# A change to a kernel

A Trainium2 kernel in raw Bass. Each change is traced through the code before it is run; then its result is given, and at the end why.

## The inputs

The reference program's inputs, by name, type and shape:

~~~text
L0_attn_x: float32 [1, 2048, 128]
L0_attn_w_down_q: float32 [64, 128]
L0_attn_w_down_kv: float32 [64, 128]
L0_attn_w_up_q: float32 [1024, 64]
L0_attn_w_up_k: float32 [1024, 64]
L0_attn_w_up_v: float32 [1024, 64]
L0_attn_w_out: float32 [128, 1024]
L0_attn_ln_scale: float32 [128]
L0_attn_ln_bias: float32 [128]
L0_ffn_Wg: float32 [16, 128]
L0_ffn_W1: float32 [16, 128, 128]
L0_ffn_b1: float32 [16, 128]
L0_ffn_W2: float32 [16, 128, 128]
L0_ffn_b2: float32 [16, 128]
L0_ffn_W3: float32 [16, 128, 128]
L0_ffn_b3: float32 [16, 128]
L1_attn_W_dkv: float32 [128, 32]
L1_attn_W_uk: float32 [32, 512]
L1_attn_W_uv: float32 [32, 512]
L1_attn_W_dq: float32 [128, 64]
L1_attn_W_uq: float32 [64, 512]
L1_attn_W_qr: float32 [64, 256]
L1_attn_W_kr: float32 [128, 32]
L1_attn_W_out: float32 [512, 128]
L1_attn_idx_wq: float32 [128, 256]
L1_attn_idx_wk: float32 [128, 64]
L1_attn_idx_w: float32 [4]
L1_attn_raw_delta: float32 [16]
L1_ffn_t_emb: float32 [4, 128]
L1_ffn_sw1: float32 [128, 256]
L1_ffn_sb1: float32 [256]
L1_ffn_sw3: float32 [128, 256]
L1_ffn_sb3: float32 [256]
L1_ffn_sw2: float32 [256, 128]
L1_ffn_sb2: float32 [128]
L1_ffn_w1: float32 [8, 128, 128]
L1_ffn_b1: float32 [8, 128]
L1_ffn_w2: float32 [8, 128, 128]
L1_ffn_b2: float32 [8, 128]
~~~

## The kernel

This version passes the check below. Parts that the changes do not touch are left out, as marked.

~~~python
import math
from contextlib import ExitStack
import numpy as np
import concourse.bass as bass
from concourse import mybir
F32 = mybir.dt.float32
F16 = mybir.dt.float16
BF16 = mybir.dt.bfloat16
U16 = mybir.dt.uint16
U32 = mybir.dt.uint32
ALU = mybir.AluOpType
ACT = mybir.ActivationFunctionType
AX = mybir.AxisListType
P = 128
T = 2048
NT = T // P
D = 128
CH = 512
NCH = T // CH
LN_EPS = 1e-5
# ... lines 21 to 23 left out
E0 = 16
# ... lines 25 to 28 left out
H1 = 8
DH1 = 64
CKV = 32
CQ = 64
ROPE1 = 32
HALF1 = ROPE1 // 2
NIDX = 4
KTS = 96
LW = 64
FAR = KTS - LW
SCALE1 = float((DH1 + ROPE1) ** -0.5)
E1 = 8
HS = 256
HR = 128
class Order:
    def __init__(self, eng, sem):
        self.eng, self.sem, self.n = eng, sem, 0
    def mark(self, ins):
        ins.then_inc(self.sem, 1)
        self.n += 1
    def wait(self):
        self.eng.wait_ge(self.sem, self.n)
# ... lines 51 to 53 left out
def inverse_root(dve, own, work, var_ready, std_ready, k):
    stats, mv, var, std, rec, t, rstd = work
    dve.wait_ge(std_ready, k + 1)
    own.link(dve.reciprocal(rec[:], std[:]))
    own.link(dve.tensor_tensor(t[:], rec[:], rec[:], ALU.mult))
    own.link(dve.tensor_tensor(t[:], t[:], var[:], ALU.mult))
    own.link(dve.tensor_scalar(t[:], t[:], -0.5, 1.5, ALU.mult, ALU.add))
    own.link(dve.tensor_tensor(rstd[:], rec[:], t[:], ALU.mult))
def layer_norm(dve, own, src, dst, work, var_ready, std_ready, k, normed=None):
    stats, mv, var, std, rec, t, rstd = work
    for i in range(NT):
        own.mark(dve.bn_stats(stats[:, i, :], src[:, i, :]))
    own.wait()
    for i in range(NT):
        own.mark(dve.bn_aggr(mv[:, i, :], stats[:, i, :]))
    own.wait()
    dve.tensor_scalar(var[:], mv[:, :, 1], LN_EPS, None, ALU.add).then_inc(var_ready, 1)
    inverse_root(dve, own, work, var_ready, std_ready, k)
    for i in range(NT):
        ins = dve.tensor_scalar(dst[:, i, :], src[:, i, :], mv[:, i, 0:1], rstd[:, i:i + 1], ALU.subtract, ALU.mult)
        if normed is None:
            own.mark(ins)
        elif i % 4 == 3:
            ins.then_inc(normed, 1)
    if normed is None:
        own.wait()
def norm_work(sb, tag):
    return (sb(f"stats{tag}", [P, NT, 6], F32), sb(f"mv{tag}", [P, NT, 2], F32),
            *(sb(f"{n}{tag}", [P, NT], F32) for n in ("var", "std", "rec", "newton", "rstd")))
def allocators(nc, ctx):
    return (lambda n, s, d: ctx.enter_context(nc.sbuf_tensor(n, s, d)),
            lambda n, s, d: ctx.enter_context(nc.psum_tensor(n, s, d)),
            lambda n: ctx.enter_context(nc.semaphore(n)))
# ... lines 87 to 91 left out
        sb, ps, sem = allocators(nc, ctx)
# ... lines 93 to 98 left out
        stats, mv, var, std, rec, t, rstd = norm_work(sb, "0")
# ... lines 100 to 103 left out
        bank = [ps(f"lat_bank{i}", [P, CH], F32) for i in range(4)]
# ... lines 105 to 223 left out
QT = CH // P
VW = 2 * DH0 + 1
LAG = 4
SLOTS = 5
WIDE = 3
# ... lines 229 to 259 left out
        sb, ps, sem = allocators(nc, ctx)
# ... lines 261 to 284 left out
        ident, ident16 = keep["ident"], keep["ident16"]
# ... lines 286 to 548 left out
        sb, _, sem = allocators(nc, ctx)
        keep = {"ident": ident, "ident16": sb("ident16", [P, P], F16)}
# ... lines 551 to 568 left out
def add_transposed(dve, pe, x, yT, ident, bank, turned, added):
# ... lines 570 to 577 left out
    def add():
        for c in range(NCH):
            dve.wait_ge(turned, c + 1)
            rows = x[:, 4 * c:4 * c + 4, :].rearrange("p t d -> p (t d)")
# ... lines 582 to 588 stand in the diff
        sb, ps, sem = allocators(nc, ctx)
        xn = sb("e0_xn", [P, NT, D], F32)
        xnT = sb("e0_xnT", [P, T], F32)
        wg = sb("wg", [P, E0], F32)
        b2 = sb("e0_b2", [E0, D], F32)
        iota = sb("iota", [P, E0], F32)
        s = sb("gate_s", [P, NT, E0], F32)
# ... lines 596 to 603 left out
        weT = sb("gate_wT", [E0, T], F32)
# ... lines 605 to 609 left out
        b13 = [sb(f"e0_b13{i}", [P, 2], F32) for i in range(RING0)]
        silu = [sb(f"e0_silu{i}", [P, CH], F32) for i in range(2)]
        hid = [sb(f"e0_hid{i}", [P, CH], F32) for i in range(2)]
        hid_hi = [sb(f"e0_hid_hi{i}", [P, CH], F16) for i in range(NCH)]
        hid_lo = [sb(f"e0_hid_lo{i}", [P, CH], F16) for i in range(NCH)]
        work = norm_work(sb, "1")
        bank = [ps(f"e0_bank{i}", [P, CH], F32) for i in range(2)]
        up = [ps(f"e0_up{i}", [P, CH], F32) for i in range(2)]
        gate = [ps(f"e0_gate{i}", [P, CH], F32) for i in range(2)]
        down = [ps(f"e0_down{i}", [P, 4, D], F32) for i in range(2)]
# ... lines 620 to 627 left out
        w_in = [sem(f"e0_w_in{i}") for i in range(RING0)]
        known = lambda n, below: isinstance(n, int) and n < below
# ... lines 630 to 638 left out
        with nc.Block() as block:
            @block.sync
            def _(sp):
# ... lines 642 to 649 left out
                def expert(e, m, ahead):
                    if not known(e, RING0):
                        sp.wait_ge(down_full, (e - RING0 + 1) * NCH)
                    load(e, m)
# ... lines 654 to 656 left out
                sp.wait_ge(early_in, EARLY_LOADS * 16)
            @block.scalar
            def _(act):
                act.wait_ge(var, 1)
                act.activation(work[3][:], work[2][:], ACT.Sqrt).then_inc(std, 1)
# ... lines 662 to 670 stand in the diff
                    act.activation(xn_hi[:, cols], xnT[:, cols], ACT.Copy).then_inc(xn_hi_ready, 1)
                def split(e, m):
                    act.wait_ge(w_in[m], (e - m) * (64 // RING0) + 64)
                    if not known(e, RING0):
                        act.wait_ge(down_full, (e - RING0 + 1) * NCH)
                    act.activation(w_hi[m][:], w[m][:], ACT.Copy).then_inc(w_hi_ready, 1)
                def high(n, c):
                    act.wait_ge(hid_ready, n + 1)
                    if not known(n, NCH):
                        act.wait_ge(down_full, n - NCH + 1)
                    act.activation(hid_hi[c][:], hid[c % 2][:], ACT.Copy).then_inc(hi_ready, 1)
# ... lines 682 to 689 stand in the diff
                        act.wait_ge(up_full, n + 1)
                        if not known(n, 2):
                            act.wait_ge(hid_ready, n - 1)
                        act.activation(silu[c % 2][:], up[c % 2][:], ACT.Silu, bias=b13[m][:, 0:1]
                                       ).then_inc(silu_ready, 1)
                        if not known(n, 1):
                            high(n - 1, (c - 1) % NCH)
                        if c == 1 and ahead:
# ... lines 698 to 703 stand in the diff
            def _(pool):
# ... lines 705 to 712 left out
                def expert(e, m, ahead):
                    for c in range(NCH):
                        n = e * NCH + c
                        pool.wait_ge(hi_ready, n + 1)
                        if not known(n, NCH):
                            pool.wait_ge(down_full, n - NCH + 1)
                        pool.tensor_tensor(hid_lo[c][:], hid[c % 2][:], hid_hi[c][:], ALU.subtract
                                           ).then_inc(lo_ready, 1)
                        if c == 1 and ahead:
                            split(e + 2, (m + 2) % RING0)
# ... lines 723 to 726 left out
            def _(dve):
# ... lines 728 to 738 left out
                def mark(mask, n, count):
                    places = iota[:, 0:n].unsqueeze(1).broadcast_to([P, NT, n])
                    for k in range(count):
                        own.link(dve.tensor_tensor(hit[:, :, 0:n] if k else mask, places,
# ... lines 743 to 800 stand in the diff
                        pe.wait_ge(xnT_ready, c - 1)
                    for j in range(4):
                        ins = pe.transpose(bank[c % 2][:, j * P:(j + 1) * P], xn[:, 4 * c + j, :], ident[:])
                    ins.then_inc(xnT_full, 1)
                pe.wait_ge(xnT_ready, NCH)
                pe.wait_ge(small_in, SMALL * 16)
                for t in range(NT):
# ... lines 808 to 829 stand in the diff
                        pe.wait_ge(down_added, n - 1)
                    for j in range(4):
                        tokens, out = slice(j * P, (j + 1) * P), down[c % 2][:, j, :]
# ... lines 833 to 835 left out
                    ins.then_inc(down_full, 1)
                def expert(e, m, ahead):
                    pe.wait_ge(w_lo_ready, e + 1)
# ... lines 839 to 846 stand in the diff
                            pe.matmul(out[:], w_hi[m][:, j, :], xn_hi[:, cols], start=True, stop=False)
                            pe.matmul(out[:], w_hi[m][:, j, :], xn_lo[:, cols], start=False, stop=False)
                            ins = pe.matmul(out[:], w_lo[m][:, j, :], xn_hi[:, cols], start=False, stop=True)
                        ins.then_inc(up_full, 1)
                        if not known(n, DOWN_LAG):
                            before = (c - DOWN_LAG) % NCH
                            put_down(n - DOWN_LAG, before, m if c >= DOWN_LAG else (m - 1) % RING0)
# ... lines 854 to 861 left out
GROUP = 16
NG = P // GROUP
# ... lines 864 to 869 left out
EARLY = 3
# ... lines 871 to 876 left out
def early_weights(early):
    used = 0
    def part(rows, *dims):
        nonlocal used
        ap = early[0:rows, used:used + math.prod(dims)]
        used += math.prod(dims)
        return ap if len(dims) == 1 else ap.rearrange("p (h c) -> p h c", h=dims[0])
    return (part(P, KW), part(P, P), part(P, NIDX * P), part(DH1, H1, CQ), part(DH1, H1, CKV), part(DH1, H1, CKV),
            part(DH1, H1, D), part(CQ, H1, ROPE1 + CKV), part(CQ, D))
EARLY_WEIGHTS = ("wkvr", "widxk", "widxq", "wuq", "wuk", "wuv", "a1_wo", "wqr", "wdqT")
EARLY_LOADS = len(EARLY_WEIGHTS)
def rotate(eng, own, dst, mu, cos, sin, turned, swapped):
# ... lines 889 to 893 left out
    own.wait()
    return eng.tensor_tensor(dst, turned, swapped, ALU.add)
def projections1(nc, dram, x, ident, keep):
# ... lines 897 to 908 stand in the diff
        xn = u[:].rearrange("p t h r -> p t (h r)")[:, :, 0:D]
        near_key = keep["far"][RING - 1][:, 0:NT, :]
# ... lines 911 to 917 stand in the diff
        flipped = sb("first_flipped", [P, FAR], U32)
        work = norm_work(sb, "2")
        bank = [ps(f"a1_bank{i}", [P, CH], F32) for i in range(4)]
# ... lines 921 to 923 left out
        far, placeT, place_ready, far_in, angle, angles_in, queries_ready, rows_ready, table_out = (
# ... lines 925 to 930 left out
        rows, QN, near, nout, qi, ki_hi, ki_lo = (
            keep[n] for n in ("rows", "queries", "near_keys", "nout", "qi", "ki_hi", "ki_lo"))
        loads = [(keep["idx_w"], "idx_w"), (keep["cap0"], "cap0"), (keep["cap"], "cap"), (cos_k, "cos_k"), (sin_k, "sin_k"),
# ... lines 934 to 945 left out
        after = {
            ("kv", 0): [("begin", 0)],
            ("qi", 3 * NCH): [("finish", 0)],
            ("xnT", 2): scores(0) + [("rank", 0)],
            ("xnT", 3): scores(1),
            ("kv", 1): [("begin", 1)],
# ... lines 952 to 966 left out
        with nc.Block() as block:
# ... lines 968 to 990 left out
            def _(act):
# ... lines 992 to 1006 left out
                def drain(n):
                    kind, i = jobs[n]
                    src = bank[n % 4]
                    kv = src[:].rearrange("p (t k) -> p t k", k=KW)
                    copies = {
                        "xnT": lambda: [(xnT[:, i * CH:(i + 1) * CH], src[:])],
                        "kv": lambda: [(rows[:, of_keys(i), 0:CKV], kv[:, :, 0:CKV]),
# ... lines 1014 to 1020 stand in the diff
                        "nout": lambda: [(nout[:, 4 * i:4 * i + 4, :],
                                          src[BESIDE, :].rearrange("c (h n) -> c h n", h=4))],
                        "near": lambda: [(near[:, P + i * CH:P + (i + 1) * CH], src[0:KW, :])],
# ... lines 1024 to 1142 left out
            def _(pe):
                def fill(n):
# ... lines 1145 to 1151 left out
                    mm = lambda out, lhsT, rhs: pe.matmul(out, lhsT, rhs, start=True, stop=True)
# ... lines 1153 to 1162 left out
                    elif kind == "wqq":
                        pe.wait_ge(keep["early_in"], EARLY_LOADS * 16)
                        for h in range(H1):
                            ins = mm(b[0:CQ, h * CKV:(h + 1) * CKV], wuq[:, h, :], wuk[:, h, :])
                    elif kind == "wall":
                        pe.wait_ge(free, free_no["wqq", 0])
# ... lines 1169 to 1175 stand in the diff
                    elif kind == "qi":
                        c = i % NCH
# ... lines 1178 to 1199 left out
                        if kind == "score":
                            first_score(*which)
# ... lines 1202 to 1207 stand in the diff
Q_SLOTS = (0, 3, 4, 7)
def index_schedule():
    slots = {}
    steps = []
    for n in range(EARLY, NT + 1):
        idx = [("idx", n, i) for i in range(len(index_chunks(n)) * NIDX)] if n < NT else []
        rank = [("rank", n - 1, i) for i in range(RANK_OPS)] if n > EARLY else []
# ... lines 1215 to 1217 left out
    total, done = sum(map(cost, steps)), 0
    slot, scored = 0, {}
    for w in steps:
        slot = max(slot, done * RANK_SLOTS // total)
# ... lines 1222 to 1228 left out
def selected_schedule(slot, ranking):
    j = slot - A_SLOT
    group = lambda kind, j: [(kind, j // NG, j % NG)] if 0 <= j < NT * NG else []
    before = [w[1:] for w in ranking.get(slot - 1, []) if w[0] == "idx"]
# ... lines 1233 to 1235 left out
    work = [("relu", *w) for w in before]
# ... lines 1237 to 1243 left out
    work += sums.get((j + 1) % NG, []) if 0 <= c < NT else []
    work += [("sum", *w) for w in before]
# ... lines 1246 to 1254 stand in the diff
    return [(t, i) for t in range(NT) for i in range(gathers(t))]
def landed(t, half):
# ... lines 1257 to 1261 left out
def selected_attention(nc, dram, x, ident, keep):
    with ExitStack() as ctx:
# ... lines 1264 to 1271 stand in the diff
        turned = sb("far_turned", [P, 16, ROPE1], F32)
        swapped = sb("far_swapped", [P, 16, ROPE1], F32)
# ... lines 1274 to 1282 left out
        idx = [ps(f"a1_idx{i}", [P, CH], F32) for i in range(2)]
# ... lines 1284 to 1288 left out
        mask_in, y_added, q_copied = (sem(n) for n in ("mask_in", "y_added", "q_copied"))
        sums_done = lambda n: n - (n + NIDX - 1) // NIDX
# ... lines 1291 to 1296 left out
        idx_no = {w: n + 1 for n, w in enumerate(w for w in schedule if w[0] == "idx")}
        rotations = [w for w in schedule if w[0] in ("keys", "spin")]
        with nc.Block() as block:
            @block.sync
            def _(sp):
# ... lines 1302 to 1306 left out
                for t in range(NT):
                    if t == 2:
                        sp.wait_ge(score_full, NG)
                        sp.dma_start(mask[:], dram["mask"]).then_inc(mask_in, 16)
                    sp.wait_ge(turn_free, free_no["q", t, 1])
# ... lines 1312 to 1317 stand in the diff
                    m = t % RING
                    if i == 0:
                        pool.wait_ge(place_ready, t + 1)
# ... lines 1321 to 1326 left out
            def _(act):
                def empty_turn(kind, t, i):
                    n = turn_no[kind, t, i]
                    src = turn[n % 2]
# ... lines 1331 to 1341 left out
                    elif kind == "p":
                        if t >= 1:
                            act.wait_ge(ctx_full, 2 * (t - 1) + i % 2 + 1)
# ... lines 1345 to 1353 stand in the diff
                        act.wait_ge(idx_full, n)
                        h, values = i % NIDX, index[t % 2][:, lo:hi]
                        if h and n > NIDX:
                            act.wait_ge(summed, sums_done(n - NIDX))
# ... lines 1358 to 1386 left out
            def _(dve):
# ... lines 1388 to 1412 left out
                def rotated_before(unit):
                    n = rotations.index(unit)
                    if n:
                        kind, t, i = rotations[n - 1]
                        if kind == "keys":
# ... lines 1418 to 1425 stand in the diff
                        h = i % NIDX
                        lo, hi = index_chunks(t)[i // NIDX]
# ... lines 1428 to 1473 left out
            def _(pe):
# ... lines 1475 to 1528 left out
                def sums(t, c):
# ... lines 1530 to 1538 left out
                    for i in range(16 * c, 16 * c + 16):
                        cols = slice((i % 4) * 32, (i % 4 + 1) * 32)
                        ins = pe.matmul(ctxp[:, (i % 16) * 32:(i % 16 + 1) * 32], far[t % RING][:, i % gathers(t), 0:CKV],
# ... lines 1542 to 1550 stand in the diff
                        sums(t, i)
                    elif kind == "idx":
# ... lines 1553 to 1557 left out
                        if n > 2:
                            pe.wait_ge(relu_ready, n - 2)
# ... lines 1560 to 1572 stand in the diff
            "near_keys": near_keys[0:KW, :],
            "nout": beside(0),
            "ctxT": beside(1),
            "qi": sb("qi", [P, NIDX, T], F16),
            "ki_hi": sb("ki_hi", [P, T], F16),
            "ki_lo": sb("ki_lo", [DH1, T], F16),
            "idx_w": sb("idx_w", [P, NIDX], F32),
            "cap0": sb("cap0", [P, KTS], F32),
            "cap": sb("cap", [P, P], F32),
            "mask": sb("mask", [P, NG, SC], U16),
            "unit": sb("unit", [P, P], U16),
            "cos_far": sb("cos_far", [P, ROPE1], F32),
            "sin_far": sb("sin_far", [P, ROPE1], F32),
            "far": [sb(f"far{i}", [P, 32, KW], F32) for i in range(RING)],
            "placeT": [sb(f"placeT{i}", [P, FAR], U32) for i in range(PLACES)],
            "far_in": [[sem(f"far_in{i}{half}") for half in range(2)] for i in range(RING)],
            "place_ready": sem("a1_place_ready"),
            "rows_ready": sem("rows_ready"),
            "table_out": [sem(f"table_out{i}") for i in range(2)],
            "angle": [sb(f"angle{i}", [P, 4, SPIN, ROPE1], F32) for i in range(2)],
            "angles_in": [sem(f"angles_in{i}") for i in range(2)],
            "queries_ready": sem("queries_ready"),
            "table": dram["key_table"],
        }
        projections1(nc, dram, x, ident, keep)
        selected_attention(nc, dram, x, ident, keep)
TOPK1 = 2
PRIME = 11
# ... lines 1601 to 1627 stand in the diff
        down = [ps(f"e1_down{i}", [P, CH], F32) for i in range(2)]
        (w_in, var, std, own_sem, normed, xnT_full, xnT_ready, up_full, act_ready, hid_ready, hid_used,
         down_read, y_ready, y_turned, out_ready, out_done) = (
             sem("e1_" + n) for n in (
# ... lines 1632 to 1639 stand in the diff
            @block.sync
            def _(sp):
                for dst, src in loads:
                    sp.dma_start(dst[:], dram[src]).then_inc(w_in, 16)
                rows = dram["out"].rearrange("(t p) d -> p t d", p=P)
                for c in range(NCH):
                    sp.wait_ge(out_ready, c + 1)
                    sp.dma_start(rows[:, 4 * c:4 * c + 4, :], x[:, 4 * c:4 * c + 4, :]).then_inc(out_done, 16)
                sp.wait_ge(out_done, NCH * 16)
            @block.scalar
# ... lines 1650 to 1660 stand in the diff
                    act.activation(silu[n % 2][:], up[n % 2][:], ACT.Silu, bias=sb13[:, 0, n % KS:n % KS + 1]
                                   ).then_inc(act_ready, 1)
                for i in range(ROUTED):
# ... lines 1664 to 1667 left out
                    act.activation(hid[n % 2][:, 0:CLASS], up[n % 2][:, 0:CLASS], ACT.Gelu, bias=b1[:, e:e + 1]
                                   ).then_inc(act_ready, 1)
# ... lines 1670 to 1681 stand in the diff
                    if n >= 2:
                        dve.wait_ge(hid_used, n - 1)
                    dve.scalar_tensor_tensor(hid[n % 2][:], gate[n % 2][:], sb13[:, 1, n % KS:n % KS + 1],
                                             silu[n % 2][:], ALU.add, ALU.mult).then_inc(hid_ready, 1)
# ... lines 1686 to 1689 left out
                for r in range(E1):
                    n = NCH + r
                    dve.wait_ge(hid_used, SHARED + (r + 1) * TOPK1)
                    own.link(dve.tensor_scalar(part[r % 2][:], down[n % 2][:, 0:CLASS], b2_sum[:, r:r + 1],
                                               0.5 / TOPK1, ALU.add, ALU.mult))
                    dve.tensor_tensor(yT[:, r:T:E1], yT[:, r:T:E1], part[r % 2][:], ALU.add).then_inc(down_read, 1)
# ... lines 1696 to 1710 stand in the diff
                    if n < SHARED:
                        if n >= 2:
                            pe.wait_ge(hid_ready, n - 1)
# ... lines 1714 to 1722 left out
                def fall(n):
# ... lines 1724 to 1734 left out
                    ins = pe.matmul(down[out % 2][:, 0:width], w, hid[n % 2][:, 0:width], start=(k == 0),
# ... lines 1736 to 1741 stand in the diff
                fall(SHARED + ROUTED - 1)
                pe.wait_ge(down_read, NCH + E1)
                add_transposed(None, pe, x, yT, ident, bank, y_turned, out_ready)()
def build(nc, dram):
    with ExitStack() as ctx:
        sb, _, sem = allocators(nc, ctx)
# ... lines 1748 to 1757 stand in the diff
    t = {"ident": np.eye(P, dtype=f32), "ident16": np.eye(P, dtype=np.float16)}
# ... lines 1759 to 1771 left out
        for part, table in zip(("cos_", "sin_"), turn(steps, scale)):
# ... lines 1773 to 1785 left out
    rest = (s > l - LW) & (s <= l)
    for name, keep in (("mask_first", [first, first_gathered]), ("mask", [rest, gathered])):
# ... lines 1788 to 1837 left out
def kernel(**inputs):
# ... lines 1839 to 1841 left out
    arrays, dram = {}, {}
    host = layouts({k: np.asarray(v) for k, v in inputs.items()})
    host.update(tables())
    for name, a in host.items():
        a = np.ascontiguousarray(a)
        arrays["in_" + name] = a
        dram[name] = nc.dram_tensor("in_" + name, a.shape, mybir.dt.from_np(a.dtype), kind="ExternalInput").ap()
    dram["out"] = nc.dram_tensor("out_0", (T, D), F32, kind="ExternalOutput").ap()
    dram["key_table"] = nc.dram_tensor("key_table", (T, KW), F32, kind="Internal").ap()
# ... lines 1851 to 1853 left out
~~~

## The check

Each version is built for the chip and then run in the instruction-level simulator with its race detector on. The run must end, and the outputs must be finite and agree with the reference within bounds. A version can fail by a data race, a semaphore race, a deadlock, NaN or inf, wrong values, a read of memory that it has not written, or a refusal by the build. The simulator fills memory that was never written with NaN and refuses most reads of bytes that still belong to an earlier tile.

## Change 1, to the kernel above

~~~diff
--- before.py
+++ after.py
@@ -582,7 +582,9 @@
             dve.tensor_tensor(rows, rows, bank[c % 2][:], ALU.add).then_inc(added, 1)
     return turn if dve is None else add
 RING0 = 4
-BIAS_AT = 2
+BIAS_AT = NCH
+TURNED_AT = 2
+WARM_LN, WARM_GATE = 6, 8
 DOWN_LAG = 3
 def layer0_experts(nc, dram, x, ident, early, early_in):
     with ExitStack() as ctx:
@@ -662,9 +664,6 @@
                 for c in range(NCH):
                     act.wait_ge(xnT_full, c + 1)
                     act.activation(xnT[:, c * CH:(c + 1) * CH], bank[c % 2][:], ACT.Copy).then_inc(xnT_ready, 1)
-                act.wait_ge(logits, 1)
-                act.activation(s[:].rearrange("p t e -> p (t e)"), bank[0][:, 0:NT * E0], ACT.Sigmoid
-                               ).then_inc(gated, 1)
                 for c in range(NCH):
                     cols = slice(c * CH, (c + 1) * CH)
                     act.wait_ge(xnT_ready, c + 1)
@@ -682,8 +681,9 @@
                 def expert(e, m, ahead):
                     for c in range(NCH):
                         n = e * NCH + c
-                        if known(n, BIAS_AT + 1) and n == BIAS_AT:
-                            for i in range(NCH):
+                        if known(n, BIAS_AT + TURNED_AT) and n >= BIAS_AT:
+                            for j in range(NCH // TURNED_AT):
+                                i = (n - BIAS_AT) * NCH // TURNED_AT + j
                                 act.wait_ge(weT_full, i + 1)
                                 act.activation(weT[:, i * CH:(i + 1) * CH], bank[i % 2][0:E0, :], ACT.Copy
                                                ).then_inc(weT_ready, 1)
@@ -698,6 +698,9 @@
                             split(e + 2, (m + 2) % RING0)
                 split(0, 0)
                 split(1, 1)
+                act.wait_ge(logits, 1)
+                act.activation(s[:].rearrange("p t e -> p (t e)"), bank[0][:, 0:NT * E0], ACT.Sigmoid
+                               ).then_inc(gated, 1)
                 every_expert(act, expert)
                 high(E0 * NCH - 1, NCH - 1)
             @block.gpsimd
@@ -743,58 +746,76 @@
                                                    atf[:, :, k:k + 1].broadcast_to([P, NT, n]), ALU.is_equal))
                         if k:
                             own.link(dve.tensor_tensor(mask, mask, hit[:, :, 0:n], ALU.add))
+                def add_bias(c):
+                    dve.wait_ge(bias_full, c + 1)
+                    dve.wait_ge(down_added, c + 1)
+                    rows = x[:, 4 * c:4 * c + 4, :].rearrange("p t d -> p (t d)")
+                    dve.tensor_tensor(rows, rows, bank[c % 2][:], ALU.add).then_inc(bias_added, 1)
+                def add_down(n, c, e):
+                    dve.wait_ge(down_full, n + 1)
+                    if not (isinstance(n, int) and n < NCH):
+                        dve.wait_ge(down_added, n - NCH + 1)
+                    if known(n, 2 * NCH) and n >= NCH:
+                        dve.wait_ge(bias_added, n - NCH + 1)
+                    for j in range(4):
+                        t = 4 * c + j
+                        ins = dve.scalar_tensor_tensor(x[:, t, :], down[c % 2][:, j, :], s[:, t, bass.ds(e, 1)],
+                                                       x[:, t, :], ALU.mult, ALU.add)
+                    ins.then_inc(down_added, 1)
+                def hidden(n, c, m):
+                    dve.wait_ge(silu_ready, n + 1)
+                    if not known(n, 2):
+                        dve.wait_ge(lo_ready, n - 1)
+                    dve.scalar_tensor_tensor(hid[c % 2][:], gate[c % 2][:], b13[m][:, 1:2], silu[c % 2][:],
+                                             ALU.add, ALU.mult).then_inc(hid_ready, 1)
+                def expert(e, m, ahead):
+                    dve.wait_ge(w_in[m], (e - m) * (64 // RING0) + 64)
+                    for c in range(NCH):
+                        n = e * NCH + c
+                        if known(n, NCH):
+                            continue
+                        if known(n, BIAS_AT + 1):
+                            dve.wait_ge(chosen_ready, 1)
+                            for i in range(NCH - DOWN_LAG):
+                                add_down(i, i, 0)
+                        hidden(n, c, m)
+                        add_down(n - DOWN_LAG, (c - DOWN_LAG) % NCH, e if c >= DOWN_LAG else e - 1)
+                        if known(n, BIAS_AT + TURNED_AT + NCH) and n >= BIAS_AT + TURNED_AT:
+                            add_bias(n - BIAS_AT - TURNED_AT)
+                dve.wait_ge(w_in[0], 64)
                 dve.wait_ge(small_in, SMALL * 16)
                 dve.wait_ge(gated, 1)
                 own.link(dve.tensor_reduce(best_of[:, :, 0:GROUPS0],
                                            s[:].rearrange("p t (g k) -> p t g k", g=GROUPS0), AX.X, ALU.max))
                 top8(best_of)
                 mark(gmask[:], GROUPS0, TOPG0)
+                hidden(0, 0, 0)
                 per_expert = gmask[:].unsqueeze(3).broadcast_to([P, NT, GROUPS0, E0 // GROUPS0])
                 own.link(dve.tensor_tensor(hit[:].rearrange("p t (g k) -> p t g k", g=GROUPS0),
                                            s[:].rearrange("p t (g k) -> p t g k", g=GROUPS0), per_expert, ALU.mult))
                 own.link(dve.tensor_scalar(gmask[:], gmask[:], -1.0, None, ALU.add))
                 own.link(dve.tensor_tensor(chosen[:].rearrange("p t (g k) -> p t g k", g=GROUPS0),
                                            hit[:].rearrange("p t (g k) -> p t g k", g=GROUPS0), per_expert, ALU.add))
+                hidden(1, 1, 0)
                 top8(chosen)
+                hidden(2, 2, 0)
                 mark(chosen[:], E0, TOPK0)
+                hidden(3, 3, 0)
                 own.link(dve.tensor_tensor(s[:], s[:], chosen[:], ALU.mult))
                 own.link(dve.tensor_reduce(total[:], s[:], AX.X, ALU.add))
                 own.link(dve.reciprocal(total[:], total[:]))
                 own.link(dve.tensor_tensor(s[:], s[:], total[:].unsqueeze(2).broadcast_to([P, NT, E0]), ALU.mult))
                 dve.tensor_scalar(s[:], s[:], ROUTE_SCALE, None, ALU.mult).then_inc(chosen_ready, 1)
-                def add_biases():
-                    for c in range(NCH):
-                        dve.wait_ge(bias_full, c + 1)
-                        rows = x[:, 4 * c:4 * c + 4, :].rearrange("p t d -> p (t d)")
-                        dve.tensor_tensor(rows, rows, bank[c % 2][:], ALU.add).then_inc(bias_added, 1)
-                    dve.wait_ge(bias_added, NCH)
-                def add_down(n, c, e):
-                    dve.wait_ge(down_full, n + 1)
-                    if not (isinstance(n, int) and n < NCH):
-                        dve.wait_ge(down_added, n - NCH + 1)
-                    for j in range(4):
-                        t = 4 * c + j
-                        ins = dve.scalar_tensor_tensor(x[:, t, :], down[c % 2][:, j, :], s[:, t, bass.ds(e, 1)],
-                                                       x[:, t, :], ALU.mult, ALU.add)
-                    ins.then_inc(down_added, 1)
-                def expert(e, m, ahead):
-                    dve.wait_ge(w_in[m], (e - m) * (64 // RING0) + 64)
-                    for c in range(NCH):
-                        n = e * NCH + c
-                        if known(n, BIAS_AT + 1) and n == BIAS_AT:
-                            add_biases()
-                        dve.wait_ge(silu_ready, n + 1)
-                        if not known(n, 2):
-                            dve.wait_ge(lo_ready, n - 1)
-                        dve.scalar_tensor_tensor(hid[c % 2][:], gate[c % 2][:], b13[m][:, 1:2], silu[c % 2][:],
-                                                 ALU.add, ALU.mult).then_inc(hid_ready, 1)
-                        if not known(n, DOWN_LAG):
-                            add_down(n - DOWN_LAG, (c - DOWN_LAG) % NCH, e if c >= DOWN_LAG else e - 1)
                 every_expert(dve, expert)
                 for c in range(NCH - DOWN_LAG, NCH):
                     add_down((E0 - 1) * NCH + c, c, E0 - 1)
             @block.tensor
             def _(pe):
+                def stay_warm(out, count):
+                    for _ in range(count):
+                        pe.matmul(out[:], ident[:], ident[:].unsqueeze(1).broadcast_to([P, CH // P, P]), start=True,
+                                  stop=True)
+                stay_warm(up[0], WARM_LN)
                 for c in range(NCH):
                     pe.wait_ge(normed, c + 1)
                     if c >= 2:
@@ -808,22 +829,24 @@
                     ins = pe.matmul(bank[0][:, t * E0:(t + 1) * E0], xnT[:, t * P:(t + 1) * P], wg[:], start=True,
                                     stop=True)
                 ins.then_inc(logits, 1)
-                def output_biases():
-                    pe.wait_ge(chosen_ready, 1)
-                    for c in range(NCH):
-                        if c >= 2:
-                            pe.wait_ge(weT_ready, c - 1)
-                        for j in range(4):
-                            ins = pe.transpose(bank[c % 2][0:E0, j * P:(j + 1) * P], s[:, 4 * c + j, :], ident[:])
-                        ins.then_inc(weT_full, 1)
+                def turn_gates(c):
+                    if c == 0:
+                        pe.wait_ge(gated, 1)
+                        stay_warm(bank[0], WARM_GATE)
+                        pe.wait_ge(chosen_ready, 1)
+                    elif c >= 2:
+                        pe.wait_ge(weT_ready, c - 1)
+                    for j in range(4):
+                        ins = pe.transpose(bank[c % 2][0:E0, j * P:(j + 1) * P], s[:, 4 * c + j, :], ident[:])
+                    ins.then_inc(weT_full, 1)
+                def output_biases(c):
                     pe.wait_ge(weT_ready, NCH)
-                    for c in range(NCH):
-                        if c >= 2:
-                            pe.wait_ge(bias_added, c - 1)
-                        for j in range(4):
-                            ins = pe.matmul(bank[c % 2][:, j * P:(j + 1) * P], weT[:, (4 * c + j) * P:(4 * c + j + 1) * P],
-                                            b2[:], start=True, stop=True)
-                        ins.then_inc(bias_full, 1)
+                    if c >= 2:
+                        pe.wait_ge(bias_added, c - 1)
+                    for j in range(4):
+                        ins = pe.matmul(bank[c % 2][:, j * P:(j + 1) * P], weT[:, (4 * c + j) * P:(4 * c + j + 1) * P],
+                                        b2[:], start=True, stop=True)
+                    ins.then_inc(bias_full, 1)
                 def put_down(n, c, m):
                     pe.wait_ge(lo_ready, n + 1)
                     if not known(n, 2):
@@ -839,8 +862,11 @@
                     for c in range(NCH):
                         n = e * NCH + c
                         cols = slice(c * CH, (c + 1) * CH)
-                        if known(n, BIAS_AT + 1) and n == BIAS_AT:
-                            output_biases()
+                        if known(n, BIAS_AT + TURNED_AT) and n >= BIAS_AT:
+                            for i in range(NCH // TURNED_AT):
+                                turn_gates((n - BIAS_AT) * NCH // TURNED_AT + i)
+                        elif known(n, BIAS_AT + TURNED_AT + NCH) and n >= BIAS_AT:
+                            output_biases(n - BIAS_AT - TURNED_AT)
                         if not known(n, 2):
                             pe.wait_ge(hid_ready, n - 1)
                         for j, out in ((0, up[c % 2]), (1, gate[c % 2])):
@@ -897,12 +923,13 @@
     with ExitStack() as ctx:
         sb, ps, sem = allocators(nc, ctx)
         xnT = sb("a1_xnT", [P, T], F32)
-        wkvr, widxk, widxq, wuq, wuk, wuv, wo, wqq, wdqT = early_weights(keep["early"])
-        wq_all = sb("wq_all", [P, H1 * (ROPE1 + CKV)], F32)
-        mu_k = sb("mu_k", [P, NT, ROPE1], F32)
+        wkvr, widxk, widxq, wuq, wuk, wuv, wo, wqq, wdqT = early_weights(keep["space"])
+        space = keep["space"]
+        wq_all = space[:, 2 * T:2 * T + CH]
+        mu_k, key_e = (space[:, 2 * T + i * CH:2 * T + (i + 1) * CH].rearrange("p (t r) -> p t r", t=NT)
+                       for i in (1, 2))
         e = sb("softplus_e", [P, NT, H1, ROPE1], F32)
         u = sb("softplus_u", [P, NT, H1, ROPE1], F32)
-        key_e = sb("softplus_key_e", [P, NT, ROPE1], F32)
         key_u = sb("softplus_key_u", [P, NT, ROPE1], F32)
         cos_k = sb("cos_k", [P, NT, ROPE1], F32)
         sin_k = sb("sin_k", [P, NT, ROPE1], F32)
@@ -911,7 +938,7 @@
         last_e = e[:, NT - SOFT:].rearrange("p t h r -> p (t h r)")
         first_index = [last_e[:, P * t * (t + 1) // 2:P * t * (t + 1) // 2 + index_width(t)] for t in range(EARLY)]
         widest = index_width(EARLY - 1)
-        first_relu = [keep["early"][:, 2 * T - (h + 1) * widest:2 * T - h * widest] for h in range(2)]
+        first_relu = [keep["space"][:, 2 * T - (h + 1) * widest:2 * T - h * widest] for h in range(2)]
         first_relu.append(sb("first_relu", [P, widest], F32))
         first_top = sb("first_top", [P, 8], F32)
         first_place = sb("first_place", [P, FAR], U32)
@@ -1014,7 +1041,7 @@
                                        (mu_k[:, of_keys(i), :], kv[:, :, CKV:])],
                         "wqq": lambda: [(wqq[:, :, ROPE1:],
                                          src[0:CQ, 0:H1 * CKV].rearrange("p (h c) -> p h c", h=H1))],
-                        "wall": lambda: [(wq_all[:], src[:])],
+                        "wall": lambda: [(wq_all, src[:])],
                         "q": lambda: [(QN[:, i, :, 0:ROPE1 + CKV], src[:].rearrange("p (h c) -> p h c", h=H1))],
                         "ki": lambda: [(ki_hi[:, i * CH:(i + 1) * CH], src[:])],
                         "qi": lambda: [(qi[:, i // NCH, (i % NCH) * CH:(i % NCH + 1) * CH], src[:])],
@@ -1169,7 +1196,7 @@
                         ins = mm(b[:], wdqT, wqq.rearrange("p h c -> p (h c)"))
                     elif kind == "q":
                         pe.wait_ge(free, free_no["wall", 0])
-                        ins = mm(b[:], xnT[:, i * P:(i + 1) * P], wq_all[:])
+                        ins = mm(b[:], xnT[:, i * P:(i + 1) * P], wq_all)
                     elif kind == "ki":
                         pe.wait_ge(free, free_no["xnT", i])
                         ins = mm(b[:], widxk, xnT[:, cols])
@@ -1202,6 +1229,8 @@
 NPAIR = NG // 2
 PLACES = 6
 A_SLOT = 2
+AHEAD = NCH - 1
+AHEAD_SLOT = NG * (NT - 2) + A_SLOT
 RANK_SLOTS = NG * (NT - 2) - 3
 RANK_OPS = 1 + TOP_OPS
 RANK_FIXED = 64
@@ -1246,9 +1275,20 @@
     work += ranking.get(slot, [])
     k = (j + 3 + NG) // (NG * SPIN)
     work += [("spin", k, 0)] if (j + 3 + NG) % (NG * SPIN) == 0 and 0 < k < NT // SPIN else []
+    part = slot - AHEAD_SLOT
+    work += [("ahead", part, 0)] if 0 <= part < 3 + AHEAD else []
     ahead = j + 2
     work += [("keys", ahead // NG, ahead % NG // HALF)] if ahead % HALF == 0 and 0 <= ahead < NT * NG and ahead != HALF else []
     return work
+SHARED_WEIGHTS = ("sw1", "sw3", "sw2", "sb13", "sb2", "e1_b1", "e1_b2")
+def shared_weights(space):
+    used = 2 * T
+    def part(*dims):
+        nonlocal used
+        ap = space[:, used:used + math.prod(dims)]
+        used += math.prod(dims)
+        return ap if len(dims) == 1 else ap.rearrange("p (a b) -> p a b", a=dims[0])
+    return part(HS), part(HS), part(KS, D), part(2, KS), part(1), part(E1), part(TOPK1, E1)
 def gathers(t):
     return 32 if t else 16
 def gather_list():
@@ -1264,8 +1304,9 @@
         sb, ps, sem = allocators(nc, ctx)
         rows, QN, near, nout, ctxT, qi, ki_hi, ki_lo, mask = (
             keep[n] for n in ("rows", "queries", "near_keys", "nout", "ctxT", "qi", "ki_hi", "ki_lo", "mask"))
-        index = [keep["early"][:, i * T:(i + 1) * T] for i in range(2)]
-        relu = [sb(f"relu{i}", [P, CH], F32) for i in range(1, NIDX)]
+        space, ahead = keep["space"], keep["ahead"]
+        index = [space[:, i * T:(i + 1) * T] for i in range(2)]
+        relu = [space[:, 2 * T + i * CH:2 * T + (i + 1) * CH] for i in range(NIDX - 1)]
         top = sb("a1_top", [P, 8], F32)
         place = sb("place", [P, FAR], U32)
         placeT, far, place_ready, far_in = (keep[n] for n in ("placeT", "far", "place_ready", "far_in"))
@@ -1312,6 +1353,10 @@
                     sp.dma_start(qT[t % 2][KW:2 * KW, 1], qT[t % 2][0:KW, 1]).then_inc(q_copied, 16)
                     if t % SPIN and 2 + t // SPIN < NT // SPIN:
                         angles(2 + t // SPIN)
+                sp.wait_ge(summed, sums_done(len(idx_no)))
+                for ap, name in zip(shared_weights(space), SHARED_WEIGHTS):
+                    sp.dma_start(ap, dram[name]).then_inc(ahead["shared_in"], 16)
+                sp.wait_ge(ahead["shared_in"], len(SHARED_WEIGHTS) * 16)
             @block.gpsimd
             def _(pool):
                 for t, i in gather_list()[FIRST_GATHERS:]:
@@ -1345,9 +1390,22 @@
                         ins = act.activation(probsT[:, i // 2, HALF * (i % 2):HALF * (i % 2) + HALF, :],
                                              src[:].rearrange("p (g l) -> p g l", g=HALF), ACT.Copy)
                     ins.then_inc(turn_free, 1)
+                def normed_ahead(part):
+                    if part == 0:
+                        act.wait_ge(ahead["var"], 1)
+                        act.activation(ahead["norm"][3][:], ahead["norm"][2][:], ACT.Sqrt).then_inc(ahead["std"], 1)
+                    elif part >= 3:
+                        c = part - 3
+                        act.wait_ge(ahead["full"], c + 1)
+                        if c == 0:
+                            act.wait_ge(place_ready, NT)
+                        act.activation(index[1][:, c * CH:(c + 1) * CH], idx[c % 2][:], ACT.Copy
+                                       ).then_inc(ahead["copied"], 1)
                 for kind, t, i in schedule:
                     if kind in TURNS and kind != "y":
                         empty_turn(kind, t, i)
+                    elif kind == "ahead":
+                        normed_ahead(t)
                     elif kind == "relu":
                         n = idx_no["idx", t, i]
                         lo, hi = index_chunks(t)[i // NIDX]
@@ -1418,8 +1476,33 @@
                             dve.wait_ge(keys_ready, keys_no(t, i))
                         else:
                             dve.wait_ge(queries_ready, 2 * t + 2)
+                def normed_ahead(part):
+                    stats, mv, var, std, rec, newton, rstd = work = ahead["norm"]
+                    done = NT * AHEAD // NCH
+                    if part == 0:
+                        dve.wait_ge(y_added, done)
+                        for n in range(done):
+                            own.mark(dve.bn_stats(stats[:, n, :], x[:, n, :]))
+                        own.wait()
+                        for n in range(done):
+                            own.mark(dve.bn_aggr(mv[:, n, :], stats[:, n, :]))
+                        own.wait()
+                        for n in range(done, NT):
+                            own.mark(dve.memset(mv[:, n, :], 1.0))
+                        own.wait()
+                        dve.tensor_scalar(var[:], mv[:, :, 1], LN_EPS, None, ALU.add).then_inc(ahead["var"], 1)
+                    elif part == 1:
+                        inverse_root(dve, own, work, ahead["var"], ahead["std"], 0)
+                    elif part >= 2 and part < 2 + AHEAD:
+                        dve.wait_ge(place_ready, NT)
+                        for n in range(4 * (part - 2), 4 * (part - 2) + 4):
+                            ins = dve.tensor_scalar(index[0][:, n * D:(n + 1) * D], x[:, n, :], mv[:, n, 0:1],
+                                                    rstd[:, n:n + 1], ALU.subtract, ALU.mult)
+                        ins.then_inc(ahead["normed"], 1)
                 for kind, t, i in schedule:
-                    if kind == "rank":
+                    if kind == "ahead":
+                        normed_ahead(t)
+                    elif kind == "rank":
                         rank(t, i)
                     elif kind == "sum":
                         n = idx_no["idx", t, i]
@@ -1542,9 +1625,21 @@
                                         probsT[:, 2, i // 4, cols], start=False, stop=(i % 16 == 15),
                                         skip_group_check=True)
                     ins.then_inc(ctx_full, 1)
+                def turn_ahead(c):
+                    pe.wait_ge(ahead["normed"], c + 1)
+                    if c >= 2:
+                        pe.wait_ge(ahead["copied"], c - 1)
+                    else:
+                        pe.wait_ge(relu_ready, len(idx_no))
+                    for j in range(4):
+                        n = 4 * c + j
+                        ins = pe.transpose(idx[c % 2][:, j * P:(j + 1) * P], index[0][:, n * D:(n + 1) * D], ident[:])
+                    ins.then_inc(ahead["full"], 1)
                 for kind, t, i in schedule:
                     if kind in TURNS:
                         fill_turn(kind, t, i)
+                    elif kind == "ahead" and t >= 3:
+                        turn_ahead(t - 3)
                     elif kind == "score":
                         scores(t, i)
                     elif kind == "ctx":
@@ -1560,13 +1655,14 @@
                         pe.matmul(out, qi[:, h, queries], ki_hi[:, lo:hi], start=True, stop=False)
                         pe.matmul(out, qi[0:DH1, h, queries], ki_lo[:, lo:hi], start=False, stop=True
                                   ).then_inc(idx_full, 1)
-def layer1_attention(nc, dram, x, ident, early, early_in):
+def layer1_attention(nc, dram, x, ident, space, early_in, ahead):
     with ExitStack() as ctx:
         sb, _, sem = allocators(nc, ctx)
         near_keys = sb("near_keys", [P, P + T], F32)
         beside = lambda n: near_keys[BESIDE, n * H1 * D:(n + 1) * H1 * D].rearrange("c (h d) -> c h d", h=H1)
         keep = {
-            "early": early,
+            "space": space,
+            "ahead": ahead,
             "early_in": early_in,
             "rows": sb("rows", [P, NT, KW], F32),
             "queries": sb("queries", [P, NT, H1, QW], F32),
@@ -1601,27 +1697,21 @@
 HASH_OFF = 7919
 CLASS = T // E1
 KS = HS // P
+TURN_AT = 3
 CLASS_EXPERTS = [[(r * PRIME + k * HASH_OFF) % E1 for k in range(TOPK1)] for r in range(E1)]
-def layer1_experts(nc, dram, x, ident):
+def layer1_experts(nc, dram, x, ident, space, ahead):
     with ExitStack() as ctx:
         sb, ps, sem = allocators(nc, ctx)
-        xn = sb("e1_xn", [P, NT, D], F32)
-        xnT = sb("e1_xnT", [P, T], F32)
+        xn, xnT = space[:, 0:T].rearrange("p (t d) -> p t d", t=NT), space[:, T:2 * T]
+        sw1, sw3, sw2, sb13, sb2, b1, b2 = shared_weights(space)
         yT = sb("yT", [P, T], F32)
-        sw1 = sb("sw1", [P, HS], F32)
-        sw3 = sb("sw3", [P, HS], F32)
-        sw2 = sb("sw2", [P, KS, D], F32)
         w1 = sb("e1_w1", [P, E1, HR], F32)
         w2 = sb("e1_w2", [HR, E1, D], F32)
-        sb13 = sb("sb13", [P, 2, KS], F32)
-        sb2 = sb("sb2", [P, 1], F32)
-        b1 = sb("e1_b1", [HR, E1], F32)
-        b2 = sb("e1_b2", [P, TOPK1, E1], F32)
         b2_sum = sb("e1_b2_sum", [P, E1], F32)
         silu = [sb(f"e1_silu{i}", [P, CH], F32) for i in range(2)]
         hid = [sb(f"e1_hid{i}", [P, CH], F32) for i in range(2)]
         part = [sb(f"e1_part{i}", [P, CLASS], F32) for i in range(2)]
-        work = norm_work(sb, "3")
+        work = ahead["norm"]
         bank = [ps(f"e1_bank{i}", [P, CH], F32) for i in range(2)]
         up = [ps(f"e1_up{i}", [P, CH], F32) for i in range(2)]
         gate = [ps(f"e1_gate{i}", [P, CH], F32) for i in range(2)]
@@ -1632,8 +1722,7 @@
                  "w_in", "var", "std", "own", "normed", "xnT_full", "xnT_ready", "up_full",
                  "act_ready", "hid_ready", "hid_used", "down_read", "y_ready", "y_turned", "out_ready",
                  "out_done"))
-        loads = [(sw1, "sw1"), (sw3, "sw3"), (sw2, "sw2"), (sb13, "sb13"), (sb2, "sb2"), (w1, "e1_w1"), (w2, "e1_w2"),
-                 (b1, "e1_b1"), (b2, "e1_b2")]
+        loads = [(w1, "e1_w1"), (w2, "e1_w2")]
         SHARED = NCH * KS
         ROUTED = E1 * TOPK1
         with nc.Block() as block:
@@ -1650,11 +1739,10 @@
             def _(act):
                 act.wait_ge(var, 1)
                 act.activation(work[3][:], work[2][:], ACT.Sqrt).then_inc(std, 1)
-                for c in range(NCH):
-                    act.wait_ge(xnT_full, c + 1)
-                    act.activation(xnT[:, c * CH:(c + 1) * CH], bank[c % 2][:], ACT.Copy).then_inc(xnT_ready, 1)
-                act.wait_ge(w_in, len(loads) * 16)
                 for n in range(SHARED):
+                    if n == TURN_AT:
+                        act.wait_ge(xnT_full, 1)
+                        act.activation(xnT[:, AHEAD * CH:], bank[0][:], ACT.Copy).then_inc(xnT_ready, 1)
                     act.wait_ge(up_full, n + 1)
                     if n >= 2:
                         act.wait_ge(hid_ready, n - 1)
@@ -1670,12 +1758,24 @@
             @block.vector
             def _(dve):
                 own = Order(dve, own_sem)
-                layer_norm(dve, own, x, xn, work, var, std, 0, normed)
-                dve.wait_ge(w_in, len(loads) * 16)
+                stats, mv, variance, _, _, _, rstd = work
+                rest = range(NT * AHEAD // NCH, NT)
+                for i in rest:
+                    own.mark(dve.bn_stats(stats[:, i, :], x[:, i, :]))
+                own.wait()
+                for i in rest:
+                    own.mark(dve.bn_aggr(mv[:, i, :], stats[:, i, :]))
+                own.wait()
+                dve.tensor_scalar(variance[:], mv[:, :, 1], LN_EPS, None, ALU.add).then_inc(var, 1)
+                inverse_root(dve, own, work, var, std, 0)
+                for i in rest:
+                    ins = dve.tensor_scalar(xn[:, i, :], x[:, i, :], mv[:, i, 0:1], rstd[:, i:i + 1], ALU.subtract,
+                                            ALU.mult)
+                ins.then_inc(normed, 1)
                 own.link(dve.tensor_tensor(b2_sum[:], b2[:, 0, :], b2[:, 1, :], ALU.add))
                 def shared_out(c):
                     dve.wait_ge(hid_used, (c + 1) * KS)
-                    dve.tensor_scalar(yT[:, c * CH:(c + 1) * CH], down[c % 2][:], sb2[:], 0.5, ALU.add, ALU.mult
+                    dve.tensor_scalar(yT[:, c * CH:(c + 1) * CH], down[c % 2][:], sb2, 0.5, ALU.add, ALU.mult
                                       ).then_inc(down_read, 1)
                 for n in range(SHARED):
                     dve.wait_ge(act_ready, n + 1)
@@ -1696,15 +1796,11 @@
                 add_transposed(dve, None, x, yT, ident, bank, y_turned, out_ready)()
             @block.tensor
             def _(pe):
-                for c in range(NCH):
-                    pe.wait_ge(normed, c + 1)
-                    if c >= 2:
-                        pe.wait_ge(xnT_ready, c - 1)
+                def turn_last():
+                    pe.wait_ge(normed, 1)
                     for j in range(4):
-                        ins = pe.transpose(bank[c % 2][:, j * P:(j + 1) * P], xn[:, 4 * c + j, :], ident[:])
+                        ins = pe.transpose(bank[0][:, j * P:(j + 1) * P], xn[:, 4 * AHEAD + j, :], ident[:])
                     ins.then_inc(xnT_full, 1)
-                pe.wait_ge(w_in, len(loads) * 16)
-                pe.wait_ge(xnT_ready, NCH)
                 def rise(n):
                     if n >= 2:
                         pe.wait_ge(act_ready, n - 1)
@@ -1736,6 +1832,12 @@
                                     stop=(k == last))
                     ins.then_inc(hid_used, 1)
                 for n in range(SHARED + ROUTED):
+                    if n == TURN_AT:
+                        turn_last()
+                    if n == AHEAD * KS:
+                        pe.wait_ge(xnT_ready, 1)
+                    if n == SHARED:
+                        pe.wait_ge(w_in, len(loads) * 16)
                     rise(n)
                     if n:
                         fall(n - 1)
@@ -1748,10 +1850,12 @@
         x = sb("x", [P, NT, D], F32)
         ident = sb("ident", [P, P], F32)
         layer0_attention(nc, dram, x, ident)
-        early, early_in = sb("early", [P, 2 * T], F32), sem("early_in")
-        layer0_experts(nc, dram, x, ident, early, early_in)
-        layer1_attention(nc, dram, x, ident, early, early_in)
-        layer1_experts(nc, dram, x, ident)
+        space, early_in = sb("space", [P, 2 * T + 3 * CH], F32), sem("early_in")
+        layer0_experts(nc, dram, x, ident, space, early_in)
+        ahead = {n: sem("ahead_" + n) for n in ("shared_in", "var", "std", "normed", "full", "copied")}
+        ahead["norm"] = norm_work(sb, "3")
+        layer1_attention(nc, dram, x, ident, space, early_in, ahead)
+        layer1_experts(nc, dram, x, ident, space, ahead)
 def tables():
     f32 = np.float32
     bfloat16 = lambda v: (np.ascontiguousarray(v, f32).view(np.uint32) >> 16).astype(np.uint16)
~~~

### Trace

1. Hunks in order.
 - Constants: BIAS_AT = 4, TURNED_AT, WARM_LN, WARM_GATE.
 - Layer-0 ACT: Sigmoid of `bank[0]` moves behind `split(1, 1)`; weT drains spread over n = 4, 5.
 - Layer-0 DVE: `hidden(0..3)` interleaved with routing; biases added one chunk at a time.
 - Layer-0 PE: warm-up matmuls into `up[0]` and `bank[0]`; `turn_gates` at n = 4, 5; `output_biases(c)` at n = 6..9.
 - `space` [P, 2T+3CH] replaces `early`; wq_all, mu_k, key_e, relu and later the shared weights sit behind 2T.
 - Schedule entries "ahead" 0..5: layer norm of 12 tiles, transposes through `idx`, copies into `index[1]`; SP loads weights.
 - Layer-1 experts: reuse of that work, only chunk 3 normed and turned.

2. Warm-up. `stay_warm(up[0], 6)` reads `ident`, filled in an earlier Block, and writes `up[0]`. The next writer is PE itself with start=True, and MATMULs complete in program order. The moving operand is [P, 4, 128], 512 fp32 columns, one bank, as the Trainium skill's PSUM page allows. The output is written as [P, 512]; whether the builder demands equal ranks is not printed, and the element counts agree. For `bank[0]`, could PE overwrite the logits before ACT reads them? `pe.wait_ge(gated, 1)` stands before the call, and gated is the Sigmoid's own increment.

3. Layer-0 start, a deadlock question. PE raises n = 0, 1, then n = 2 wants hid_ready >= 1. ACT does xn_hi, split 0 and 1, Sigmoid, silu 0. DVE waits `w_in[0] >= 64`, small_in, gated, then `hidden(0)` wants silu_ready 1. Nothing among these waits on chosen_ready. `hidden(2)` wants lo_ready 1: lo(0) needs hi(0), which ACT issues at n = 1 after silu(1), needing hid_ready 1. `hidden(3)` wants silu_ready 4 and lo_ready 2: ACT n = 2 gives hi(1), n = 3 gives silu(3) with hid_ready 2. PE n = 3 runs put_down(0), which wants lo_ready 1. All are met before chosen_ready.

4. n = 4. PE waits chosen_ready 1, which DVE reaches after hidden(3); turns 0 and 1 go to bank[0], bank[1]. ACT waits weT_full 1, 2, copies, then silu(4), high(3). high(3) comes only after this; does anything before chosen_ready need lo(3)? hidden(3) needs only lo_ready 2, so no. DVE, expert 1: waits chosen_ready, add_down(0) (down_full 1, from PE n = 3), hidden(4) with lo_ready 3 from hi(2) at ACT n = 3, add_down(1) with down_full 2.
 n = 5: turn_gates(2), (3) wait weT_ready 1, 2, both given; put_down(2) waits down_added 1, given at DVE n = 4.

5. Biases. n = 6: output_biases(0) waits weT_ready 4, so bank[0]'s last drain is done. DVE: hidden(6), add_down(3), add_bias(0) with bias_full 1 and down_added 1. n = 7: add_down(4) waits down_added 1, bias_added 1; then add_bias(1). n = 8: PE wants bias_added 1; add_down(5) wants bias_added 2, then add_bias(2) wants down_added 3. n = 9: add_down(6) wants 3; add_bias(3). n = 10: add_down(7) wants 4. add_down(8) wants down_added 5, and add_down(4) already followed add_bias(0). The removed final `wait_ge(bias_added, NCH)` is thus replaced. This needs n to be an int up to 10, so experts 0 to 2 must be unrolled; `every_expert` is not printed, while `known(e, RING0)` speaks for static first experts.

6. hid reuse: `hidden(n)` waits lo_ready n-1, and lo waits hi, so both readers of hid[n % 2] are done. Gate banks: PE waits hid_ready n-1. Does routing lose order through the interleaving? Its ops still use `own.link`, and hidden touches other buffers.

7. Space. wq_all is 8*64 = 512 columns, mu_k and key_e are 16*32 = 512 each: three CH pieces. relu takes the same three pieces in the next Block. The shared weights take 256+256+256+4+1+8+16 = 797 of 1536 columns. In layer 1 the total grows only by the norm buffers, under 1 KiB; in layer 0 by 6 KiB, whose total cannot be formed from the printed lines.

8. SP loads over relu. The last readers of relu are DVE's sums. `sp.wait_ge(summed, sums_done(len(idx_no)))`: for a count divisible by 4 this is three quarters, exactly the non-zero h sums. The ACT writes precede those sums. The seven DMAs share one semaphore, but the wait is for the full 7*16, so no partial count is used, as the skill's DMA page asks.

9. Ahead placement. AHEAD_SLOT = 8*14+2 = 114, j = 112, tile 14. Part 0 on DVE waits y_added 12, i.e. y of tile 11; its ctx falls near j = 96 plus a small lag. The exact y slot is left out; a lag of two whole tiles would be needed to block. RANK_SLOTS = 109, so idx and rank work lies before 114.

10. Part 0: stats for 12 tiles, own.wait, aggr, own.wait, memset of mv 12..15, own.wait, then var over all 16: no unwritten bytes. ACT Sqrt waits var 1; part 1 waits std 1 and ends on linked ops. Parts 2..4 write index[0] tiles 0..11. Its earlier users are tile 14's relu, sums and rank; `dve.wait_ge(place_ready, NT)` follows tile 15's rank. PE parts 3..5 wait normed 1, 2, 3, each from the preceding slot.

11. PSUM `idx`: could turn_ahead overwrite an undrained score? c = 0, 1 wait relu_ready len(idx_no), every relu; c = 2 waits copied 1. ACT writes index[1] after full c+1 and, first, place_ready NT, closing against tile 15's rank reads. PE with t < 3 falls past every printed branch, the last being `elif kind == "idx"`. rotations and idx_no filter by kind, so numbering is unchanged.

12. Layer-1 experts. xn is index[0]'s range, xnT is index[1]'s; columns 0..1535 were filled before. DVE norms tiles 12..15, normed = 1. PE: n = 0, 1 rise; fall(0) waits hid_ready 1, which DVE gives after its norm; the norm needs std, ACT's first act. No cycle. At n = 3 turn_last precedes rise(3); ACT copies before waiting up_full 4. At n = 6 (chunk 3) PE waits xnT_ready 1. `w_in` now covers w1, w2, used by PE alone from n = 8, where it waits 32. Biases, sb13 and b2 landed in the previous block, since SP waited there. add_transposed reuses bank[0] after that xnT_ready wait. sb2 is now a [P, 1] access pattern and is passed as `sb2`, legal as a pointer scalar.

13. Weighing. No certain fault was found. The riskiest new access is ACT's copy into index[1] while rank of tile 15 may read it, closed by `act.wait_ge(place_ready, NT)`. The residual doubts are unprinted: the slot of y, the unrolling, the warm-up operand's shape check. The forecast is a pass; failing that, a deadlock or a refusal.

Verdict before the run: it passes the check (chance of passing: 77 in 100).

### Result

The version passed the check. It also gave the right result on a Trainium2 chip.

## Why change 1 passed

A near version failed with a data race:

~~~text
RaceCondition: Single-core race (core 0)
READ(gate_s) without proper synchronization with prior op WRITE(gate_s) which is DVE instruction #1998, but this READ is only synchronized with DVE instructions through #1997.
Prior Instruction I-31498 : DVE TensorScalarPtr wait:S[e0_own]>=122 out=[dt.float32@gate_s_set:[[256, 128], [1, 256]]] in=[dt.float32@gate_s_set:[[256, 128], [1, 256]], 2.5] op0=AluOpType.mult reverse0=False op1=AluOpType.bypass reverse1=False apply_transpose=False is_tensor_scalar_addr=False is_scalar_tensor_tensor=False is_tensor_tensor_scan=False negate_second_output=False  update:S[e0_chosen_ready]++1
[cut]
~~~

From that version to this one:

~~~diff
--- before.py
+++ after.py
@@ -776,4 +776,5 @@
                             continue
                         if known(n, BIAS_AT + 1):
+                            dve.wait_ge(chosen_ready, 1)
                             for i in range(NCH - DOWN_LAG):
                                 add_down(i, i, 0)
~~~

The easiest place to break is the first read of the gates by `add_down`. The last routing op, `dve.tensor_scalar(s[:], s[:], ROUTE_SCALE, ...).then_inc(chosen_ready, 1)`, is not passed through `own.link`; its only completion signal is `chosen_ready`. `add_down(0, 0, 0)` then reads `s[:, t, bass.ds(e, 1)]` on the same engine. Its own wait is `down_full >= 1`, which PE gives from `put_down(0)` at n = 3, before PE's `pe.wait_ge(chosen_ready, 1)` at n = 4, so it does not imply that `s` is written.

The old order was safe because `add_biases` ran at n = 2 and waited on `bias_full`, which PE raised only after `chosen_ready`; the first `add_down` came at n = 3.

Here `dve.wait_ge(chosen_ready, 1)` stands before `add_down(i, i, 0)`. The near version differs only by lacking it. The message names the pair's write, instruction #1998 on `gate_s`, multiplying by 2.5 and updating `e0_chosen_ready`, with the reader synchronized through #1997. The reader is not printed; likely it is `add_down(0, 0, 0)`. `add_down(1, ...)` needs `down_full >= 2`, raised after PE's wait.

The rule comes from the message and from the Trainium skill's VectorE page: program order does not make a same-engine read after a write safe.

The trace in hindsight. The outcome was reached without asking about the deciding hazard. Step 4 lists "waits chosen_ready, add_down(0)" only as a deadlock check, and never says that this wait orders the read of `s`.

Step 6 is false: "Its ops still use `own.link`". The last routing op, the scaling of `s`, signals only `chosen_ready`. Step 13 therefore names the copy into `index[1]` as the riskiest access instead.

The other recounted numbers hold, among them 797 columns, slot 114 and parts 0 to 5. Steps 5, 9 and 10 rest partly on left-out lines: the unrolling, the y slot, and where `place_ready` is raised. The pass settles those doubts and the warm-up operand's shape for this build.

To carry over. When a reordering moves a consumer ahead of the step that used to order it through another engine, check that a wait or an explicit drain that covers the producer's completion still stands before the consumer, even when both run on VectorE.
